# A change to a kernel

A Trainium2 kernel in raw Bass. Each change is traced through the code before it is run; then its result is given, and at the end why.

## The inputs

From the reference program:

~~~python
kernel_name = 'mk_flamingo_gated_d1_seqx_r4_439fe1'
~~~

The reference program's inputs, by name, type and shape:

~~~text
x: float32 [8, 256, 512]
ctx_2048: float32 [8, 256, 512]
g_xattn: float32 [1]
g_ffn: float32 [1]
L0_xattn_Wq: float32 [1024, 512]
L0_xattn_Wk: float32 [512, 128]
L0_xattn_Wv: float32 [512, 128]
L0_xattn_Wsk: float32 [512, 128]
L0_xattn_Wsv: float32 [512, 128]
L0_xattn_Wo: float32 [512, 512]
L0_ffn_w_router: float32 [512, 128]
L0_ffn_w_gate: float32 [512, 2048]
L0_ffn_w_up: float32 [512, 2048]
L0_ffn_w_down: float32 [256, 512]
L0_ffn_amplitudes: float32 [128, 8, 2]
L0_ffn_expert_scale: float32 [128]
L0_ffn_shared_w_gate: float32 [512, 512]
L0_ffn_shared_w_up: float32 [512, 512]
L0_ffn_shared_w_down: float32 [512, 512]
~~~

## The kernel

This version passes the check below. Parts that the changes do not touch are left out, as marked.

~~~python
from contextlib import ExitStack
import numpy as np
import concourse.bass as bass
from concourse import mybir
ALU = mybir.AluOpType
ACT = mybir.ActivationFunctionType
AX = mybir.AxisListType
F32 = mybir.dt.float32
F32R = mybir.dt.float32r
P = 128
B, T, HID = 8, 256, 512
H, HK = 32, 8
G = H // HK
D = HID // H
W = 64
NB = T // W
HC = HID // P
TB = T // P
NT = B * TB
UNITS = HK * NB
GROUPS = B * HK
LN_EPS = 1e-5
PASSES = (("hi", "hi"), ("lo", "hi"), ("hi", "lo"))
PARTS = len(PASSES)
DATA, FINE, TOP = W, W + PARTS * D, W + PARTS * D + 2
ROWS = TOP + 2
MASKED = -float(2.0 ** 100)
E, TOPK, KB, FI = 128, 4, 8, 256
FS = 512
FFN_EPS = 1e-8
NG = 4
GT = B * T // NG
TOK = B * T
NS, NE = FS // P, KB * FI // P
SHARED, SDOWN, EXPERT = 1, 1 + NS, 3 + NS
DOWN = EXPERT + NE
HALF = FI // P
TILES = GT // P
# ... lines 39 to 77 stand in the diff
    base = -(-nc.sbuf_base // 64) * 64
    KIB = 1024
    def at(name, where, shape, dt=F32):
        return nc.alloc_sbuf_tensor_at(name, shape, dt, offset=base + where)
    def ps(name, shape):
        return ctx.enter_context(nc.psum_tensor(name, shape, F32))
    def sem(name):
        return ctx.enter_context(nc.semaphore(name))
    WQ = {h: at(f"wq_{h}", n * 16 * KIB, [P, 2 * HC, HID], F32R) for n, h in enumerate(("hi", "lo"))}
    WKV = {h: at(f"wkv_{h}", (32 + n * 8) * KIB, [P, 4, HC, P], F32R) for n, h in enumerate(("hi", "lo"))}
    AT = {h: at(f"actT_{h}", (48 + n * 8) * KIB, [P, 2 * HC, T], F32R) for n, h in enumerate(("hi", "lo"))}
    QS = at("q_stack", 64 * KIB, [P, HK, 2, NB, 2 * W], F32R)
    KS = at("k_stack", 96 * KIB, [P, HK, 2, NB, 2 * W], F32R)
    Q = {h: at(f"qT_{h}", (128 + n * 4) * KIB, [P, 2, NB, 2, W], F32R) for n, h in enumerate(("hi", "lo"))}
# ... lines 92 to 98 stand in the diff
    OT = {h: at(f"oT_{h}", (184 + n * 4) * KIB, [P, TB, HC, P], F32R) for n, h in enumerate(("hi", "lo"))}
    O = at("o_rows", 192 * KIB, [P, TB, HID])
# ... lines 101 to 107 stand in the diff
    mixed, cB = big[:, 0:2, :], big[:, 2:4, :]
    SG = at("silu_gate", 96 * KIB, [P, 2, GT])
    logitsT = at("logitsT", 100 * KIB, [P, NG, GT])
    BS = at("basis", 100 * KIB, [P, 2, GT])
    PR_ = at("probs", 108 * KIB, [P, NT, E + 4])
# ... lines 113 to 127 left out
    ident = at("ident", 205 * KIB, [P, P])
    onehot, slopes = at("onehot", 205 * KIB + 512, [P, W]), at("slopes", 205 * KIB + 768, [P, HK, 2, 2])
    key_rows = at("key_rows", 206 * KIB, [P, 2, W])
# ... lines 131 to 137 left out
    gates, tg = little("gates", [P, 2]), little("tanh_gates", [P, 2])
    RI = little("inv_sums", [P, TB, G])
    amp, amp2, mix = little("amp", [P, KB, 2]), little("amp2", [P, KB]), little("mix", [P, KB])
    escale, mix_sum = little("escale", [P, 1]), little("mix_sum", [P, 1])
# ... lines 142 to 147 stand in the diff
    ST = ps("ps_scoresT", [P, 2, 2, 4 * W])
    POB = ps("ps_o", [P, 2, T])
    PNM = ps("ps_o_max", [P, 2, T])
    PO, PN, PM = POB[:, 0, :], PNM[:, 0, :], PNM[0:HK, 1, 0:P]
    PG = SA[:, :, :, :].rearrange("p s h n -> p s (h n)")
    PU = ST[:, :, :, :].rearrange("p s h n -> p s (h n)")
    PC = [POB[:, :, :].rearrange("p h n -> p (h n)"), PNM[:, :, :].rearrange("p h n -> p (h n)")]
    ident_in, consts_in, gates_in = sem("ident_in"), sem("consts_in"), sem("gates_in")
    ctx_in, x_in, x1_in = sem("ctx_in"), sem("x_in"), sem("x1_in")
    stage_in = [sem(f"stage_in{n}") for n in range(8)]
    weights_hi, weights_dve, weights_pool = sem("weights_hi"), sem("weights_dve"), sem("weights_pool")
    ones_set, tg_done, q_rows_set, k_rows_set = sem("ones_set"), sem("tg_done"), sem("q_rows_set"), sem("k_rows_set")
    dve_chain, pool_chain = sem("dve_chain"), sem("pool_chain")
    stats_done, rstd_done, xn_done = sem("stats_done"), sem("rstd_done"), sem("xn_done")
    prep_t, prep_hi = sem("prep_t"), sem("prep_hi")
# ... lines 163 to 169 stand in the diff
    oT_mm, oT_hi, wo_mm, x1_st, x1_ag, x1_rt, x1_n = (
        sem("oT_mm"), sem("oT_hi"), sem("wo_mm"), sem("x1_st"), sem("x1_ag"), sem("x1_rt"), sem("x1_n"))
    xT_mm, xT_hi, x1_kept, xT_kept = sem("xT_mm"), sem("xT_hi"), sem("x1_kept"), sem("xT_kept")
    xT_in = [sem(f"xT_in{q}") for q in range(NG - 1)]
# ... lines 174 to 184 left out
    x_t = a["x"].rearrange("b (t p) d -> p b t d", p=P)
# ... lines 186 to 193 left out
    halves = [kv_half(0), kv_half(1)]
# ... lines 195 to 199 left out
    FIRST_Q, FIRST_V, FIRST_O = 2, 2 + 2 * HC, 4 + 2 * HC
    BY_DVE = FIRST_V
# ... lines 202 to 205 left out
    def wait_split(eng, n):
        if n < BY_DVE:
            eng.wait_ge(weights_dve, n + 1)
        else:
            eng.wait_ge(weights_pool, n - BY_DVE + 1)
# ... lines 211 to 213 left out
    def passed(*job):
        return JOBS[job] + 1
    def tile_columns(i):
        src, t = i // TB, i % TB
# ... lines 218 to 227 left out
    def cols(w, n):
        return w.rearrange("(c p) n -> p c n", p=P)[:, :, n * P:(n + 1) * P]
# ... lines 230 to 245 left out
        return DL[h][:, s].rearrange("p (c j) n -> p c (j n)", c=HALF)
    def down_bank(t):
        return PJ[:, t % 2, :] if t // 2 % 2 == 0 else PC[t % 2]
# ... lines 249 to 258 stand in the diff
            dst = stage[:, n % 8, :]
# ... lines 260 to 303 stand in the diff
            for dst, src in zip(raw_places(idx), (first, second)):
# ... lines 305 to 355 stand in the diff
        load_shared(3)
        def spread_row(k):
            if k < 2:
# ... lines 359 to 385 left out
    def _(pool):
# ... lines 387 to 399 left out
        def x_roots(b):
            pool.wait_ge(stats_done, TB * (b + 1))
            inverse_roots(mv, ve, rstd, tmp, b).then_inc(rstd_done, 1)
        def x1_roots(b):
            pool.wait_ge(x1_ag, TB * (b + 1))
            inverse_roots(x1_mv, x1_ve, x1_rstd, x1_tmp, b).then_inc(x1_rt, 1)
        def weights_low(n):
            pool.wait_ge(weights_hi, n + 1)
            pool.tensor_tensor(halves[n][1]["lo"], staged(n), halves[n][1]["hi"].bitcast(F32),
                               ALU.subtract).then_inc(weights_pool, 1)
        def split_lo(idx):
            pool.wait_ge(w_hi, idx * 2 + 2)
            for src, hi, lo in zip(raw_places(idx), split_places("hi", idx), split_places("lo", idx)):
                pool.tensor_tensor(lo, src, hi.bitcast(F32), ALU.subtract).then_inc(w_lo, 1)
# ... lines 414 to 446 stand in the diff
            for t in range(NG):
                pool.wait_ge(basis_done, e * NG + t + 1)
                if e == 2 or e == 3:
                    pool.wait_ge(basis_done, (e - HALF) * NG + t + 1)
                dst = mixed[:, e % HALF, group_columns(t)]
# ... lines 452 to 458 left out
    def _(act):
        def weights_high(n):
            act.wait_ge(stage_in[n % 8], 16 * (n // 8) + 16)
            act.activation(halves[n][1]["hi"], staged(n), ACT.Copy).then_inc(weights_hi, 1)
        def key_rows_out(g):
            act.activation(KS[:, g].rearrange("p v j (s w) -> p v (j s) w", s=2),
                           key_rows[:].unsqueeze(2).broadcast_to([P, 2, NB * 2, W]), ACT.Copy).then_inc(k_rows_set, 1)
        def prep_high(b, i):
            act.wait_ge(prep_t, 4 * b + i + 1)
# ... lines 468 to 486 stand in the diff
            if j == 0 and g >= 2:
                act.wait_ge(pv_mm, g - 1)
# ... lines 489 to 492 left out
        def pv_out(n):
            act.wait_ge(pv_mm, n + 1)
            if n >= 1:
                act.wait_ge(o_turned, n)
            act.activation(OS[:], PO, ACT.Copy).then_inc(oT_out, 1)
# ... lines 498 to 502 left out
        def x_high(b, t):
            act.wait_ge(xT_mm, TB * b + t + 1)
            act.activation(xT_place("hi", b, t), chunks(PJ[:, bank("x", b, t), :]), ACT.Copy).then_inc(xT_hi, 1)
        def split_hi(idx, used=None):
# ... lines 507 to 511 left out
        def logits_high(q):
            act.wait_ge(router_mm, q + 1)
            act.activation(logitsT[:, q, :], PG[:, q % 2 if q < 3 else 0, :], ACT.Copy).then_inc(logits_out, 1)
        def silu(q):
            act.wait_ge(gate_mm, q + 1)
# ... lines 517 to 536 stand in the diff
        act.activation(tg[:], gates[:], ACT.Tanh).then_inc(tg_done, 1)
# ... lines 538 to 577 stand in the diff
            if q == 7:
                split_hi(SHARED + 2, (up_mm, used[0, 3] + 1))
            if q == 8:
                split_hi(SHARED + 3, (up_mm, used[1, 3] + 1))
# ... lines 582 to 594 left out
            act.activation(DL["hi"][:, t % 2], at_tile(hT, t), ACT.Copy).then_inc(sd_hi, 1)
# ... lines 596 to 630 left out
    def _(dve):
# ... lines 632 to 647 left out
        def weights_low(n):
            dve.wait_ge(weights_hi, n + 1)
            dve.tensor_tensor(halves[n][1]["lo"], staged(n), halves[n][1]["hi"].bitcast(F32),
                              ALU.subtract).then_inc(weights_dve, 1)
        def prep_low(b, i):
            dve.wait_ge(prep_hi, 4 * b + i + 1)
            dve.tensor_tensor(AT["lo"][tile_columns(i)], chunks(PJ[:, bank("prep", b, i), :]),
# ... lines 655 to 663 stand in the diff
            dve.tensor_tensor(Q["lo"][:, r // 2, :, r % 2, :],
                              PJ[:, bank("q", b, r), 0:T].rearrange("p (i w) -> p i w", i=NB),
                              Q["hi"][:, r // 2, :, r % 2, :].bitcast(F32), ALU.subtract).then_inc(pj_done, 1)
        def v_out(b):
            dve.wait_ge(v_mm, b + 1)
            dve.tensor_copy(VT[:, b % 2].rearrange("p j s w -> p s j w"),
                            PJ[:, bank("v", b, 0), :].rearrange("p (s j w) -> p s j w", s=2, j=NB)).then_inc(pj_done, 1)
# ... lines 671 to 674 left out
            dve.tensor_copy(VA[:, :, :, 0:D], PJ[:, bank("turn_v", b, 0), :].rearrange(
                "p (j g d) -> p j g d", j=NB, g=HK)).then_inc(pj_done, 1)
        def maxima(n):
# ... lines 678 to 681 left out
            keys = 4 * W if i else 2 * W
            dve.tensor_reduce(NM[:, g % 2].rearrange("p (a i) -> p a i", a=2)[:, :, i], SA[:, n % 2, :, 0:keys],
# ... lines 684 to 690 stand in the diff
            dve.wait_ge(o_turned, n + 1)
            v = PN.rearrange("p (t r e) -> p t r e", t=TB, r=G)
            dve.reciprocal(RI[:], v[:, :, :, D]).then_inc(inv_done, 1)
# ... lines 694 to 699 left out
        def rows_low(b, t):
            dve.wait_ge(oT_hi, TB * b + t + 1)
            dve.tensor_tensor(OT["lo"][:, t], chunks(PJ[:, bank("rows", b, t), :]),
                              OT["hi"][:, t].bitcast(F32), ALU.subtract).then_inc(pj_done, 1)
# ... lines 704 to 709 left out
            dve.scalar_tensor_tensor(out=X1[:, t, :], in0=PJ[:, bank("wo", b, t), :], scalar=tg[:, 0:1],
                                     in1=X1[:, t, :], op0=ALU.mult, op1=ALU.add).then_inc(pj_done, 1)
# ... lines 712 to 721 left out
        def x_low(b, t):
            dve.wait_ge(xT_hi, TB * b + t + 1)
            dve.tensor_tensor(xT_place("lo", b, t), chunks(PJ[:, bank("x", b, t), :]),
                              xT_place("hi", b, t).bitcast(F32), ALU.subtract).then_inc(pj_done, 1)
        def times(q, dst):
            dve.wait_ge(silu_done, q + 1)
            dve.wait_ge(up_mm, q + 1)
            return dve.tensor_tensor(dst, PU[:, q % 2, :], SG[:, q % 2, :], ALU.mult).then_inc(prod_done, 1)
        def shared_times(q):
            n, t = TILES_S[q]
# ... lines 732 to 790 stand in the diff
            link(dve.tensor_tensor(amp[:], amp[:], amp[:], ALU.mult))
            link(dve.tensor_tensor(amp2[:], amp[:, :, 0], amp[:, :, 1], ALU.add))
# ... lines 793 to 844 left out
            dve.tensor_tensor(DL["lo"][:, t % 2], at_tile(hT, t), DL["hi"][:, t % 2].bitcast(F32),
                              ALU.subtract).then_inc(sd_lo, 1)
# ... lines 847 to 870 left out
            dve.tensor_tensor(pair_part("lo", p % 2), pair_rows(p), pair_part("hi", p % 2).bitcast(F32),
                              ALU.subtract).then_inc(d_lo, 1)
# ... lines 873 to 885 left out
    def _(pe):
        def product(out, stat, mov, cs, before=None):
# ... lines 888 to 921 left out
        def queries(b, r):
            dst = take_bank("q", b, r)
            product(dst[:, 0:T], lambda h, c: WQ[h][:, c, r * P:(r + 1) * P], lambda h, c: AT[h][:, c, :], range(2 * HC),
                    (lambda c: wait_split(pe, FIRST_Q + c)) if b == 0 and r == 0 else None).then_inc(q_mm, 1)
        def turn_v(b):
            dst = take_bank("turn_v", b, 0)
            pe.wait_ge(pj_done, passed("v", b, 0))
            for j in range(NB):
                ins = pe.transpose(dst[:, j * P:(j + 1) * P], VT[:, b % 2, j].rearrange("p s w -> p (s w)"), ident[:])
            ins.then_inc(v_turned, 1)
        def scores(n):
# ... lines 933 to 940 stand in the diff
            keys = KS[0:TOP, g].rearrange("p v j n -> p (v j) n")[:, i:i + 3 * blocks - 2:3, :]
            for c in range(2):
                ins = pe.matmul(SA[:, n % 2, c, 0:blocks * 2 * W], QS[0:TOP, g, c, i, :], keys, start=True, stop=True)
            ins.then_inc(s_mm, 1)
        def turn_max(n):
# ... lines 946 to 953 stand in the diff
            g, j = divmod(u, NB)
            if j == 0:
                pe.wait_ge(max_in[g], 32 * (b + 1))
# ... lines 957 to 962 left out
        def times_v(n):
# ... lines 964 to 968 left out
            for j in range(NB):
                cols_j = min(2 * W, T - j * W)
                for r in range(G):
                    ins = pe.matmul(PO[32 * r:32 * r + 2 * D, j * W:j * W + cols_j], VA[:, j, g, :],
                                    PT[:, n % 2, 2 * j:2 * j + cols_j // W, r, :],
                                    start=j == 0, stop=j == NB - 1, skip_group_check=True)
            ins.then_inc(pv_mm, 1)
        def turn_o(n):
# ... lines 977 to 983 stand in the diff
        def turn_rows(b, t):
            dst = take_bank("rows", b, t)
            pe.wait_ge(o_done, HK * (b + 1))
# ... lines 987 to 989 left out
        def times_wo(b, t):
            dst = take_bank("wo", b, t)
            pe.wait_ge(pj_done, passed("rows", b, t))
            product(dst, lambda h, c: OT[h][:, t, c, :], lambda h, c: WO[h][:, c, :], range(HC)).then_inc(wo_mm, 1)
# ... lines 994 to 1028 left out
        def shared_gate_up(q):
            n, t = TILES_S[q]
            pe.wait_ge(w_lo, 2 * (SHARED + n) + 2)
            gate_up(q, (SHARED + n) % 2, t)
# ... lines 1033 to 1035 left out
        for src in range(2):
            ins = keys_values("k", 0, src, 0)
        ins.then_inc(k_mm, 1)
        for r in range(G):
            queries(0, r)
# ... lines 1041 to 1089 stand in the diff
                pe.wait_ge(pj_done, len(JOBS))
            if q >= 2:
                pe.wait_ge(logits_in, q - 1)
# ... lines 1093 to 1156 left out
    onehot, per_head = np.zeros((P, W), np.float32), np.zeros((P, H), np.float32)
# ... lines 1158 to 1185 left out
~~~

## The check

Each version is built for the chip and then run in the instruction-level simulator with its race detector on. The run must end, and the outputs must be finite and agree with the reference within bounds. A version can fail by a data race, a semaphore race, a deadlock, NaN or inf, wrong values, a read of memory that it has not written, or a refusal by the build. The simulator fills memory that was never written with NaN and refuses most reads of bytes that still belong to an earlier tile.

## Change 1, to the kernel above

~~~diff
--- before.py
+++ after.py
@@ -39,39 +39,40 @@
 PAIRS = NT // 2
 LAST = NE - 1
 SPILLED = B - 2
-LAG = 12
-NM_TURN, PV, PV_OUT, TURN_O, NORM = 6, LAG + 5, LAG + 6, LAG + 8, LAG + 9
-PREP, V_PROJ, K_PROJ, TURN_V = (0, 2, 4, 6), (8, 9), (10, 11), 14
-Q_PROJ, TURN_ROWS, TIMES_WO, TURN_X = (16, 20, 22, 25), (18, 19), (21, 23), (28, 29)
-STATS, NORMALISE = (12, 13), (15, 16)
-X1_ROOTS, X1_NORMALISE = 25, 27
-STACK_K = tuple(4 * g + LAG + 4 for g in range(HK))
-STACK_Q = tuple(max(4 * g + LAG + 4, 27 + g // 2) for g in range(HK))
+LAG = 14
+NM_TURN, PV, PV_OUT, TURN_O, NORM = 5, LAG + 5, LAG + 6, LAG + 9, LAG + 10
+TURNS_BETWEEN = (TURN_O - NM_TURN) // NB
+LOAD_ROWS, STATS, NORMALISE = -59, (-48, -47), (-38, -37)
+PREP, K_PROJ, Q_PROJ, V_PROJ = (-32, -31, -30, -29), (-27, -26), (-24, -22, -20, -18), (-4, -3)
+KEEP_K, KEEP_Q = K_PROJ[1] + 2, Q_PROJ[3] + 2
+TURN_V, TURN_ROWS, TIMES_WO, TURN_X = 16, (53, 54), (56, 58), (63, 64)
+LOAD_X1, X1_ROOTS, X1_NORMALISE, KEEP_X = 42, 59, (62, 63), 67
+PAIRED = HK // 2
+STACK_K = tuple(4 * g + LAG + 4 - UNITS for g in range(HK))
+STACK_Q = tuple(8 * p + LAG + 8 - UNITS for p in range(PAIRED))
 END = B * UNITS
-SLOTS = END + UNITS
+SLOTS = END + UNITS + 6
+def due(n, offset, first=0):
+    b, rest = divmod(n - offset, UNITS)
+    return b if rest == 0 and first <= b < B else None
+def group_due(n, offset):
+    g, rest = divmod(n - offset, NB)
+    return g if rest == 0 and 0 <= g < GROUPS else None
 TILES_S = [(n, t) for n in (0, 1) for t in range(3)] + [(0, 3), (1, 3)] + [(n, t) for n in (2, 3) for t in range(4)]
-ROUTER_AT = {0: 0, 2: 1, 4: 2, 30: 3}
-SHARED_AT = {13: 0, 15: 1, 19: 2, 22: 3, 25: 4, 27: 5}
+ROUTER_AT = {0: 0, 3: 1, 6: 2, 34: 3}
+SHARED_AT = {15: 0, 17: 1, 20: 2, 23: 3, 25: 4, 28: 5}
 FIRST_TILES = len(SHARED_AT)
 def projections():
     order = [("prep", 0, i) for i in range(4)] + [("k", 0, 0)] + [("q", 0, r) for r in range(G)] + [("v", 0, 0)]
+    order += [("prep", 1, i) for i in range(4)] + [("k", 1, 0)]
+    kinds = [("prep", PREP, 2), ("k", K_PROJ[1:], 2), ("q", Q_PROJ, 1), ("v", V_PROJ[1:], 1), ("turn_v", (TURN_V,), 0),
+             ("rows", TURN_ROWS, 0), ("wo", TIMES_WO, 0), ("x", TURN_X, 0)]
     for n in range(SLOTS):
-        b, s = divmod(n, UNITS)
-        if b + 1 < B:
-            if s in PREP:
-                order.append(("prep", b + 1, PREP.index(s)))
-            if s == V_PROJ[1]:
-                order.append(("v", b + 1, 0))
-            if s == K_PROJ[1]:
-                order.append(("k", b + 1, 0))
-            if s in Q_PROJ:
-                order.append(("q", b + 1, Q_PROJ.index(s)))
-        if b < B and s == TURN_V:
-            order.append(("turn_v", b, 0))
-        if b >= 1:
-            for name, at in (("rows", TURN_ROWS), ("wo", TIMES_WO), ("x", TURN_X)):
-                if s in at:
-                    order.append((name, b - 1, at.index(s)))
+        for kind, offsets, first in kinds:
+            for i, offset in enumerate(offsets):
+                b = due(n, offset, first)
+                if b is not None:
+                    order.append((kind, b, i))
     return {job: n for n, job in enumerate(order)}
 def build(nc, a, out):
     ctx = ExitStack()
@@ -92,7 +93,7 @@
     VT = at("vT", 136 * KIB, [P, 2, NB, 2, W])
     CTX = at("ctx_rows", 140 * KIB, [P, TB, HID])
     XN = at("xn_rows", 144 * KIB, [P, TB, HID])
-    K = {"hi": at("kT_hi", 148 * KIB, [P, 2, NB, 2, W], F32R), "lo": at("kT_lo", 208 * KIB, [P, 2, NB, 2, W], F32R)}
+    K = {h: at(f"kT_{h}", (148 + n * 2) * KIB, [P, NB, 2, W], F32R) for n, h in enumerate(("hi", "lo"))}
     WO = {h: at(f"wo_{h}", (152 + n * 8) * KIB, [P, HC, HID], F32R) for n, h in enumerate(("hi", "lo"))}
     PT = at("probsT", 168 * KIB, [P, 2, 2 * NB, G, W])
     stage = at("w_stage", 168 * KIB, [P, 8, HID])
@@ -101,7 +102,7 @@
     OS = at("oT_sums", 196 * KIB, [P, T])
     VA = at("v_ones", 197 * KIB, [P, NB, HK, 2 * D])
     X1 = at("x1_rows", 201 * KIB, [P, TB, HID])
-    NMT = {h: at(f"max_{h}", (212 + n) * KIB, [HK, 2, P], F32R) for n, h in enumerate(("hi", "lo"))}
+    NMT = {h: at(f"max_{h}", (212 + 2 * n) * KIB, [HK, 4, P], F32R) for n, h in enumerate(("hi", "lo"))}
     XT = {h: at(f"xnT_{h}", n * 32 * KIB, [P, HC, TOK], F32R) for n, h in enumerate(("hi", "lo"))}
     big = at("big", 64 * KIB, [P, 4, TOK])
     hT = big[:, :, :]
@@ -142,6 +143,8 @@
     per_tile = {n: little(n, [P, NT]) for n in ("row_max", "row_sum", "row_inv", "top_sum", "top_inv")}
     x1_kept_d = nc.dram_tensor("x1_kept", (B, T, HID), F32).ap().rearrange("b (t p) d -> p b t d", p=P)
     xT_kept_d = nc.dram_tensor("xT_kept", (SPILLED, 2, P, HC, T), F32).ap()
+    q_kept_d = nc.dram_tensor("q_kept", (2, HK, PARTS, D, 2 * NB * 2 * W), F32).ap()
+    k_kept_d = nc.dram_tensor("k_kept", (2, HK, PARTS, D, NB * 2 * W), F32).ap()
     c_rows = nc.dram_tensor("coeff_rows", (KB, TOK), F32).ap()
     PJ = ps("ps_proj", [P, 2, HID])
     SA = ps("ps_scores", [P, 2, 2, 4 * W])
@@ -163,7 +166,9 @@
     q_mm, k_mm, v_mm, q_hi, k_hi = sem("q_mm"), sem("k_mm"), sem("v_mm"), sem("q_hi"), sem("k_hi")
     pj_done = sem("pj_done")
     v_turned = sem("v_turned")
-    k_in, q_in, max_in = ([sem(f"{n}_in{g}") for g in range(HK)] for n in ("k", "q", "max"))
+    k_kept, q_kept = sem("k_kept"), sem("q_kept")
+    k_in, max_in = ([sem(f"{n}_in{g}") for g in range(HK)] for n in ("k", "max"))
+    q_in = [sem(f"q_in{p}") for p in range(PAIRED)]
     s_mm, max_done, nm_t, nm_hi, nm_lo = sem("s_mm"), sem("max_done"), sem("nm_t"), sem("nm_hi"), sem("nm_lo")
     st_mm, exp_done, pv_mm, oT_out, o_turned, inv_done, o_done = (
         sem("st_mm"), sem("exp_done"), sem("pv_mm"), sem("oT_out"), sem("o_turned"), sem("inv_done"), sem("o_done"))
@@ -249,10 +254,10 @@
     block = ctx.enter_context(nc.Block())
     @block.sync
     def _(sp):
+        sp.dma_start(XN[:], x_t[:, 0]).then_inc(x_in, 16)
+        sp.dma_start(ident[:], a["identity"]).then_inc(ident_in, 16)
         sp.dma_start(CTX[:], ctx_t[:, 0]).then_inc(ctx_in, 16)
-        sp.dma_start(ident[:], a["identity"]).then_inc(ident_in, 16)
-        sp.dma_start(XN[:], x_t[:, 0]).then_inc(x_in, 16)
-        for n in range(len(halves)):
+        def weight(n):
             if n >= 8:
                 wait_split(sp, n - 8)
             src = halves[n][0]
@@ -260,44 +265,43 @@
             if len(src.shape) == 3:
                 dst = chunks(dst)
             sp.dma_start(dst, src).then_inc(stage_in[n % 8], 16)
-            if n == 1:
-                for dst, src in ((onehot[:], a["onehot"]), (slopes[:], a["slopes"]), (key_rows[:], a["key_rows"])):
-                    sp.dma_start(dst, src).then_inc(consts_in, 16)
-            if n == 9:
-                for dst, src in ((gates[:, 0:1], a["g_xattn"].partition_broadcast(P)),
-                                 (gates[:, 1:2], a["g_ffn"].partition_broadcast(P)),
-                                 (amp[:], a["L0_ffn_amplitudes"]),
-                                 (escale[:], a["L0_ffn_expert_scale"].rearrange("(e o) -> e o", o=1))):
-                    sp.dma_start(dst, src).then_inc(gates_in, 16)
         def load_rows(b):
             sp.wait_ge(prep_t, 4 * b)
+            sp.dma_start(XN[:], x_t[:, b]).then_inc(x_in, 16)
             sp.dma_start(CTX[:], ctx_t[:, b]).then_inc(ctx_in, 16)
-            sp.dma_start(XN[:], x_t[:, b]).then_inc(x_in, 16)
+        def keep_k(b):
+            sp.wait_ge(pj_done, passed("k", b, 0))
+            for j, (_, part) in enumerate(PASSES):
+                sp.dma_start(k_kept_d[b % 2, :, j], K[part][:].rearrange("p j s w -> p (j s w)").bitcast(F32)
+                             ).then_inc(k_kept, 16)
+        def keep_q(b):
+            sp.wait_ge(pj_done, passed("q", b, G - 1))
+            for j, (part, _) in enumerate(PASSES):
+                sp.dma_start(q_kept_d[b % 2, :, j], Q[part][:].rearrange("p a i r w -> p (a i r w)").bitcast(F32)
+                             ).then_inc(q_kept, 16)
         def stack_k(b, g):
-            sp.wait_ge(pj_done, passed("k", b, 0))
+            sp.wait_ge(k_kept, 16 * PARTS * (b + 1))
             if b == 0:
                 sp.wait_ge(k_rows_set, g + 1)
             else:
                 sp.wait_ge(st_mm, (b - 1) * UNITS + NB * (g + 1))
-            for j, (_, part) in enumerate(PASSES):
-                src = K[part][g * D:(g + 1) * D, b % 2].rearrange("p j s w -> p (j s w)")
-                sp.dma_start(KS[DATA + j * D:DATA + (j + 1) * D, g].rearrange("p v j n -> p v (j n)").bitcast(F32),
-                             src.unsqueeze(1).broadcast_to([D, 2, NB * 2 * W]).bitcast(F32)).then_inc(k_in[g], 16)
-        def stack_q(b, g):
-            sp.wait_ge(pj_done, passed("q", b, G - 1))
+            rows = k_kept_d[b % 2, g].rearrange("j d n -> (j d) n")
+            sp.dma_start(KS[DATA:FINE, g].rearrange("p v j n -> p v (j n)").bitcast(F32),
+                         rows.unsqueeze(1).broadcast_to([PARTS * D, 2, NB * 2 * W])).then_inc(k_in[g], 16)
+        def stack_q(b, p):
+            gs = slice(2 * p, 2 * p + 2)
+            sp.wait_ge(q_kept, 16 * PARTS * (b + 1))
             if b == 0:
-                sp.wait_ge(q_rows_set, 2 * (g + 1))
+                sp.wait_ge(q_rows_set, 4 * (p + 1))
             else:
-                sp.wait_ge(st_mm, (b - 1) * UNITS + NB * (g + 1))
-            for j, (part, _) in enumerate(PASSES):
-                sp.dma_start(QS[DATA + j * D:DATA + (j + 1) * D, g].rearrange("p a i n -> p (a i n)").bitcast(F32),
-                             Q[part][g * D:(g + 1) * D].rearrange("p a i r w -> p (a i r w)").bitcast(F32)
-                             ).then_inc(q_in[g], 16)
+                sp.wait_ge(st_mm, (b - 1) * UNITS + 2 * NB * (p + 1))
+            sp.dma_start(QS[DATA:FINE, gs].rearrange("p g a i n -> p g (a i n)").bitcast(F32),
+                         q_kept_d[b % 2, gs].rearrange("g j d n -> (j d) g n")).then_inc(q_in[p], 16)
         def stack_max(n):
             sp.wait_ge(nm_lo, n + 1)
             for j, h in enumerate(("hi", "lo")):
                 sp.dma_start(QS[TOP + j:TOP + j + 1, n % HK].rearrange("p a i n -> p (a i) n").bitcast(F32),
-                             NMT[h][:, n % 2, :].bitcast(F32)).then_inc(max_in[n % HK], 16)
+                             NMT[h][:, n % 4, :].bitcast(F32)).then_inc(max_in[n % HK], 16)
         def load(idx, first, second):
             if idx >= 2:
                 sp.wait_ge(w_lo, (idx - 1) * 2)
@@ -305,51 +309,79 @@
                 sp.dma_start(dst.rearrange("p (c n) -> p c n", c=src.shape[1]), src).then_inc(raw_in[idx % 2], 16)
         def load_shared(n):
             load(SHARED + n, cols(a["L0_ffn_shared_w_gate"], n), cols(a["L0_ffn_shared_w_up"], n))
+        for n in range(FIRST_O):
+            weight(n)
+            if n == 1:
+                for dst, src in ((onehot[:], a["onehot"]), (slopes[:], a["slopes"]), (key_rows[:], a["key_rows"])):
+                    sp.dma_start(dst, src).then_inc(consts_in, 16)
         load_rows(1)
+        keep_k(0)
+        for n in range(FIRST_O, len(halves)):
+            weight(n)
         for g in range(HK):
             stack_k(0, g)
-            stack_q(0, g)
+        keep_q(0)
+        for p in range(PAIRED):
+            stack_q(0, p)
+        keep_k(1)
+        for dst, src in ((gates[:, 0:1], a["g_xattn"].partition_broadcast(P)),
+                         (gates[:, 1:2], a["g_ffn"].partition_broadcast(P)),
+                         (amp[:], a["L0_ffn_amplitudes"]),
+                         (escale[:], a["L0_ffn_expert_scale"].rearrange("(e o) -> e o", o=1))):
+            sp.dma_start(dst, src).then_inc(gates_in, 16)
         for n in range(SLOTS):
-            b, s = divmod(n, UNITS)
-            if n >= NM_TURN + 1 and (n - NM_TURN - 1) % NB == 0 and (n - NM_TURN - 1) // NB < GROUPS:
-                stack_max((n - NM_TURN - 1) // NB)
-            for at_slot, stack in ((STACK_K, stack_k), (STACK_Q, stack_q)):
-                for g in range(HK):
-                    if n >= at_slot[g] and (n - at_slot[g]) % UNITS == 0 and (n - at_slot[g]) // UNITS + 1 < B:
-                        stack((n - at_slot[g]) // UNITS + 1, g)
-            if s == PREP[3] + 2 and b + 2 < B:
-                load_rows(b + 2)
-            if b >= 1:
-                if s == 8:
-                    if b >= 2:
-                        sp.wait_ge(xT_mm, TB * (b - 1))
-                    sp.dma_start(X1[:], x_t[:, b - 1]).then_inc(x1_in, 16)
-                for t in range(TB):
-                    if s == TIMES_WO[t] + 2:
-                        sp.wait_ge(pj_done, passed("wo", b - 1, t))
-                        sp.dma_start(x1_kept_d[:, b - 1, t], X1[:, t, :]).then_inc(x1_kept, 16)
-            if b >= 2 and s == 0 and b - 2 < SPILLED:
-                sp.wait_ge(pj_done, passed("x", b - 2, TB - 1))
+            m = group_due(n, NM_TURN + 1)
+            if m is not None:
+                stack_max(m)
+            b = due(n, KEEP_K, 2)
+            if b is not None:
+                keep_k(b)
+            b = due(n, KEEP_Q, 1)
+            if b is not None:
+                keep_q(b)
+            for g in range(HK):
+                b = due(n, STACK_K[g], 1)
+                if b is not None:
+                    stack_k(b, g)
+            for p in range(PAIRED):
+                b = due(n, STACK_Q[p], 1)
+                if b is not None:
+                    stack_q(b, p)
+            b = due(n, LOAD_ROWS, 2)
+            if b is not None:
+                load_rows(b)
+            b = due(n, LOAD_X1)
+            if b is not None:
+                if b >= 1:
+                    sp.wait_ge(xT_mm, TB * b)
+                sp.dma_start(X1[:], x_t[:, b]).then_inc(x1_in, 16)
+            for t in range(TB):
+                b = due(n, TIMES_WO[t] + 2)
+                if b is not None:
+                    sp.wait_ge(pj_done, passed("wo", b, t))
+                    sp.dma_start(x1_kept_d[:, b, t], X1[:, t, :]).then_inc(x1_kept, 16)
+            b = due(n, KEEP_X)
+            if b is not None and b < SPILLED:
+                sp.wait_ge(pj_done, passed("x", b, TB - 1))
                 for j, h in enumerate(("hi", "lo")):
-                    sp.dma_start(xT_kept_d[b - 2, j].rearrange("p c n -> p (c n)"),
+                    sp.dma_start(xT_kept_d[b, j].rearrange("p c n -> p (c n)"),
                                  OT[h][:, :, :, :].rearrange("p t c n -> p (t c n)").bitcast(F32)).then_inc(xT_kept, 16)
-            if b == B - 1:
-                if s == 13:
-                    for g in range(HK):
-                        sp.wait_ge(q_in[g], 48 * B)
-                    router = cols(a["L0_ffn_w_router"], 0)
-                    load(0, router[:, 0:2], router[:, 2:4])
-                    load_shared(0)
-                if s >= 14 and s < 14 + SPILLED:
-                    m = s - 14
-                    sp.wait_ge(pj_done, passed("q", B - 1, G - 1))
-                    sp.wait_ge(xT_kept, 32 * (m + 1))
-                    for j, h in enumerate(("hi", "lo")):
-                        sp.dma_start(XT[h][:, :, m * T:(m + 1) * T].bitcast(F32), xT_kept_d[m, j]).then_inc(xT_in[m // 2], 16)
-                if s == 24:
-                    load_shared(1)
-                if s == 28:
-                    load_shared(2)
+            s = n - (END - UNITS)
+            if s == 1:
+                sp.wait_ge(q_kept, 16 * PARTS * B)
+                router = cols(a["L0_ffn_w_router"], 0)
+                load(0, router[:, 0:2], router[:, 2:4])
+                load_shared(0)
+            if 14 <= s < 14 + SPILLED:
+                m = s - 14
+                sp.wait_ge(pj_done, passed("v", B - 1, 0))
+                sp.wait_ge(xT_kept, 32 * (m + 1))
+                for j, h in enumerate(("hi", "lo")):
+                    sp.dma_start(XT[h][:, :, m * T:(m + 1) * T].bitcast(F32), xT_kept_d[m, j]).then_inc(xT_in[m // 2], 16)
+            if s == 24:
+                load_shared(1)
+            if s == 28:
+                load_shared(2)
         sp.wait_ge(xT_mm, NT)
         sp.wait_ge(x1_kept, 16 * NT)
         sp.dma_start(X[:, :, :].rearrange("p (b t) d -> p b t d", t=TB), x1_kept_d).then_inc(all_in, 16)
@@ -414,33 +446,37 @@
         link(pool.memset(half[:], -0.5))
         x_roots(0)
         pool.wait_ge(consts_in, 48)
-        for g in range(HK):
+        def query_rows(g):
             for c in range(2):
                 pool.tensor_tensor(QS[:, g, c].rearrange("p i (r w) -> p i r w", r=2),
                                    onehot[:].unsqueeze(1).unsqueeze(1).broadcast_to([P, NB, 2, W]),
                                    slopes[:, g, c].unsqueeze(1).unsqueeze(3).broadcast_to([P, NB, 2, W]),
                                    ALU.mult).then_inc(q_rows_set, 1)
-            if g == 3:
-                weights_low(FIRST_V)
-                weights_low(FIRST_V + 1)
+        for g in range(4):
+            query_rows(g)
+        weights_low(FIRST_V)
+        weights_low(FIRST_V + 1)
+        x_roots(1)
+        for g in range(4, HK):
+            query_rows(g)
         pool.memset(VA[:], 1.0).then_inc(ones_set, 1)
         for n in range(FIRST_O, len(halves)):
             weights_low(n)
-        x_roots(1)
         for n in range(SLOTS):
-            b, s = divmod(n, UNITS)
-            if s == STATS[1] + 1 and b + 2 < B:
-                x_roots(b + 2)
-            if b >= 1 and s == X1_ROOTS:
-                x1_roots(b - 1)
-            if b == B - 1:
-                if s == 19:
-                    split_lo(0)
-                if s == 21:
-                    split_lo(SHARED)
-                if s == 31:
-                    split_lo(SHARED + 1)
-            if b == B and s == LAG:
+            b = due(n, STATS[1] + 1, 2)
+            if b is not None:
+                x_roots(b)
+            b = due(n, X1_ROOTS)
+            if b is not None:
+                x1_roots(b)
+            s = n - (END - UNITS)
+            if s == 19:
+                split_lo(0)
+            if s == 21:
+                split_lo(SHARED)
+            if s == 31:
+                split_lo(SHARED + 1)
+            if n == END + LAG:
                 pool.wait_ge(st_mm, END)
                 pool.memset(PR_[:, :, E:E + 4], -5.0).then_inc(pads_set, 1)
         def add_up(e):
@@ -468,19 +504,20 @@
             act.activation(AT["hi"][tile_columns(i)], chunks(PJ[:, bank("prep", b, i), :]), ACT.Copy).then_inc(prep_hi, 1)
         def k_high(b):
             act.wait_ge(k_mm, b + 1)
-            act.activation(K["hi"][:, b % 2].rearrange("p j s w -> p s j w"),
+            if b >= 1:
+                act.wait_ge(k_kept, 16 * PARTS * b)
+            act.activation(K["hi"][:].rearrange("p j s w -> p s j w"),
                            PJ[:, bank("k", b, 0), :].rearrange("p (s j w) -> p s j w", s=2, j=NB),
                            ACT.Copy).then_inc(k_hi, 1)
         def q_high(b, r):
             if b >= 1 and r == 0:
-                for g in range(HK):
-                    act.wait_ge(q_in[g], 48 * b)
+                act.wait_ge(q_kept, 16 * PARTS * b)
             act.wait_ge(q_mm, G * b + r + 1)
             act.activation(Q["hi"][:, r // 2, :, r % 2, :],
                            PJ[:, bank("q", b, r), 0:T].rearrange("p (i w) -> p i w", i=NB), ACT.Copy).then_inc(q_hi, 1)
         def max_high(n):
             act.wait_ge(nm_t, n + 1)
-            act.activation(NMT["hi"][:, n % 2, :], PM, ACT.Copy).then_inc(nm_hi, 1)
+            act.activation(NMT["hi"][:, n % 4, :], PM, ACT.Copy).then_inc(nm_hi, 1)
         def exponentials(n):
             g, j = n // NB, n % NB
             act.wait_ge(st_mm, n + 1)
@@ -517,20 +554,28 @@
             if q >= 2:
                 act.wait_ge(prod_done, q - 1)
             act.activation(SG[:, q % 2, :], PG[:, q % 2, :], ACT.Silu).then_inc(silu_done, 1)
-        for n in range(2):
+        prep_high(0, 0)
+        prep_high(0, 1)
+        for n in range(3):
             weights_high(n)
+        prep_high(0, 2)
+        prep_high(0, 3)
+        for n in range(3, 7):
+            weights_high(n)
+        k_high(0)
+        for n in range(7, FIRST_V):
+            weights_high(n)
+        act.wait_ge(consts_in, 48)
+        for r in range(G):
+            key_rows_out(2 * r)
+            key_rows_out(2 * r + 1)
+            q_high(0, r)
+            if r == 1:
+                weights_high(FIRST_V)
+                weights_high(FIRST_V + 1)
         for i in range(4):
-            prep_high(0, i)
-        for n in range(2, FIRST_V):
-            weights_high(n)
-            if n == 2:
-                act.wait_ge(consts_in, 48)
-            key_rows_out(n - 2)
-        k_high(0)
-        weights_high(FIRST_V)
-        weights_high(FIRST_V + 1)
-        for r in range(G):
-            q_high(0, r)
+            prep_high(1, i)
+        k_high(1)
         for n in range(FIRST_O, len(halves)):
             weights_high(n)
         act.wait_ge(gates_in, 64)
@@ -538,40 +583,44 @@
         for n in range(BY_DVE, len(halves)):
             wait_split(act, n)
         for n in range(SLOTS):
-            b, s = divmod(n, UNITS)
-            if 0 <= s - 1 and b + 1 < B:
-                if s - 1 in PREP:
-                    prep_high(b + 1, PREP.index(s - 1))
-                if s - 1 == K_PROJ[1]:
-                    k_high(b + 1)
-                if s - 1 in Q_PROJ:
-                    q_high(b + 1, Q_PROJ.index(s - 1))
-            if b >= 1:
-                for t in range(TB):
-                    if s - 1 == TURN_ROWS[t]:
-                        rows_high(b - 1, t)
-                    if s - 1 == TURN_X[t]:
-                        x_high(b - 1, t)
+            for i in range(4):
+                b = due(n, PREP[i] + 1, 2)
+                if b is not None:
+                    prep_high(b, i)
+            b = due(n, K_PROJ[1] + 1, 2)
+            if b is not None:
+                k_high(b)
+            for i in range(G):
+                b = due(n, Q_PROJ[i] + 1, 1)
+                if b is not None:
+                    q_high(b, i)
+            for t in range(TB):
+                b = due(n, TURN_ROWS[t] + 1)
+                if b is not None:
+                    rows_high(b, t)
+                b = due(n, TURN_X[t] + 1)
+                if b is not None:
+                    x_high(b, t)
             if LAG <= n < END + LAG:
                 exponentials(n - LAG)
-            if n >= NM_TURN and (n - NM_TURN) % NB == 0 and (n - NM_TURN) // NB < GROUPS:
-                max_high((n - NM_TURN) // NB)
-            if n >= PV_OUT and (n - PV_OUT) % NB == 0 and (n - PV_OUT) // NB < GROUPS:
-                pv_out((n - PV_OUT) // NB)
-            if b == B - 1:
-                if s == 18:
-                    split_hi(0)
-                if s == 20:
-                    for g in range(HK):
-                        act.wait_ge(k_in[g], 48 * B)
-                    split_hi(SHARED)
-                if s == 30:
-                    split_hi(SHARED + 1)
-            if b == B:
-                if s - 1 in ROUTER_AT:
-                    logits_high(ROUTER_AT[s - 1])
-                if s - 1 in SHARED_AT:
-                    silu(SHARED_AT[s - 1])
+            m = group_due(n, NM_TURN)
+            if m is not None:
+                max_high(m)
+            m = group_due(n, PV_OUT)
+            if m is not None:
+                pv_out(m)
+            s = n - (END - UNITS)
+            if s == 18:
+                split_hi(0)
+            if s == 20:
+                act.wait_ge(k_kept, 16 * PARTS * B)
+                split_hi(SHARED)
+            if s == 30:
+                split_hi(SHARED + 1)
+            if n - 1 - END in ROUTER_AT:
+                logits_high(ROUTER_AT[n - 1 - END])
+            if n - 1 - END in SHARED_AT:
+                silu(SHARED_AT[n - 1 - END])
         used = {(n, t): q for q, (n, t) in enumerate(TILES_S)}
         for q in range(FIRST_TILES, len(TILES_S)):
             silu(q)
@@ -655,9 +704,9 @@
                               AT["hi"][tile_columns(i)].bitcast(F32), ALU.subtract).then_inc(pj_done, 1)
         def k_low(b):
             dve.wait_ge(k_hi, b + 1)
-            dve.tensor_tensor(K["lo"][:, b % 2].rearrange("p j s w -> p s j w"),
+            dve.tensor_tensor(K["lo"][:].rearrange("p j s w -> p s j w"),
                               PJ[:, bank("k", b, 0), :].rearrange("p (s j w) -> p s j w", s=2, j=NB),
-                              K["hi"][:, b % 2].bitcast(F32).rearrange("p j s w -> p s j w"), ALU.subtract
+                              K["hi"][:].bitcast(F32).rearrange("p j s w -> p s j w"), ALU.subtract
                               ).then_inc(pj_done, 1)
         def q_low(b, r):
             dve.wait_ge(q_hi, G * b + r + 1)
@@ -684,7 +733,7 @@
                               AX.X, ALU.max, negate=True).then_inc(max_done, 1)
         def max_low(n):
             dve.wait_ge(nm_hi, n + 1)
-            dve.tensor_tensor(NMT["lo"][:, n % 2, :], PM, NMT["hi"][:, n % 2, :].bitcast(F32),
+            dve.tensor_tensor(NMT["lo"][:, n % 4, :], PM, NMT["hi"][:, n % 4, :].bitcast(F32),
                               ALU.subtract).then_inc(nm_lo, 1)
         def norm(n):
             b, g = divmod(n, HK)
@@ -732,59 +781,79 @@
             times(q, hT[:, n, group_columns(t)])
         row_stats(0, 0)
         row_stats(0, 1)
+        prep_low(0, 0)
+        prep_low(0, 1)
+        weights_low(0)
         normalise(0, 0)
         normalise(0, 1)
-        weights_low(0)
         weights_low(1)
-        for i in range(4):
-            prep_low(0, i)
-        for n in range(2, BY_DVE):
+        weights_low(2)
+        prep_low(0, 2)
+        prep_low(0, 3)
+        for n in range(3, 7):
             weights_low(n)
         k_low(0)
+        for n in range(7, BY_DVE):
+            weights_low(n)
         for r in range(G):
             q_low(0, r)
+            if r == 1:
+                row_stats(1, 0)
+                row_stats(1, 1)
         v_out(0)
-        row_stats(1, 0)
-        row_stats(1, 1)
         normalise(1, 0)
         normalise(1, 1)
+        for i in range(4):
+            prep_low(1, i)
+        k_low(1)
         for n in range(SLOTS):
-            b, s = divmod(n, UNITS)
             if n < END:
                 maxima(n)
-            if b + 1 < B:
-                if s - 1 in PREP:
-                    prep_low(b + 1, PREP.index(s - 1))
-                if s - 1 == V_PROJ[1]:
-                    v_out(b + 1)
-                if s - 1 == K_PROJ[1]:
-                    k_low(b + 1)
-                if s - 1 in Q_PROJ:
-                    q_low(b + 1, Q_PROJ.index(s - 1))
-            if b < B and s - 1 == TURN_V:
+            for i in range(4):
+                b = due(n, PREP[i] + 1, 2)
+                if b is not None:
+                    prep_low(b, i)
+            b = due(n, K_PROJ[1] + 1, 2)
+            if b is not None:
+                k_low(b)
+            for i in range(G):
+                b = due(n, Q_PROJ[i] + 1, 1)
+                if b is not None:
+                    q_low(b, i)
+            b = due(n, V_PROJ[1] + 1, 1)
+            if b is not None:
+                v_out(b)
+            b = due(n, TURN_V + 1)
+            if b is not None:
                 v_turned_out(b)
-            if b >= 1:
-                for t in range(TB):
-                    if s - 1 == TURN_ROWS[t]:
-                        rows_low(b - 1, t)
-                    if s - 1 == TIMES_WO[t]:
-                        residual(b - 1, t)
-                    if s == X1_NORMALISE + t - 0:
-                        x1_normalise(b - 1, t)
-                    if s - 1 == TURN_X[t]:
-                        x_low(b - 1, t)
-            if n >= NM_TURN and (n - NM_TURN) % NB == 0 and (n - NM_TURN) // NB < GROUPS:
-                max_low((n - NM_TURN) // NB)
-            if n >= NORM and (n - NORM) % NB == 0 and (n - NORM) // NB < GROUPS:
-                norm((n - NORM) // NB)
-            if b + 2 < B:
-                for t in range(TB):
-                    if s == STATS[t]:
-                        row_stats(b + 2, t)
-                    if s == NORMALISE[t]:
-                        normalise(b + 2, t)
-            if b == B and s - 1 in SHARED_AT:
-                shared_times(SHARED_AT[s - 1])
+            for t in range(TB):
+                b = due(n, TURN_ROWS[t] + 1)
+                if b is not None:
+                    rows_low(b, t)
+                b = due(n, TIMES_WO[t] + 1)
+                if b is not None:
+                    residual(b, t)
+                b = due(n, TURN_X[t] + 1)
+                if b is not None:
+                    x_low(b, t)
+                b = due(n, X1_NORMALISE[t])
+                if b is not None:
+                    x1_normalise(b, t)
+            m = group_due(n, NM_TURN)
+            if m is not None:
+                max_low(m)
+            m = group_due(n, NORM)
+            if m is not None:
+                norm(m)
+            for t in range(TB):
+                b = due(n, STATS[t], 2)
+                if b is not None:
+                    row_stats(b, t)
+                b = due(n, NORMALISE[t], 2)
+                if b is not None:
+                    normalise(b, t)
+            if n - 1 - END in SHARED_AT:
+                shared_times(SHARED_AT[n - 1 - END])
         probs = PR_[:, :, 0:E]
         def mixture():
             dve.wait_ge(gates_in, 64)
@@ -933,8 +1002,8 @@
             b, u = divmod(n, UNITS)
             g, i = divmod(u, NB)
             if i == 0:
-                pe.wait_ge(k_in[g], 48 * (b + 1))
-                pe.wait_ge(q_in[g], 48 * (b + 1))
+                pe.wait_ge(k_in[g], 16 * (b + 1))
+                pe.wait_ge(q_in[g // 2], 16 * (b + 1))
             if n >= 2:
                 pe.wait_ge(max_done, n - 1)
             blocks = 2 if i else 1
@@ -946,8 +1015,8 @@
             pe.wait_ge(max_done, NB * (n + 1))
             if n >= 1:
                 pe.wait_ge(nm_lo, n)
-            if n >= 4:
-                pe.wait_ge(o_done, n - 3)
+            if n > TURNS_BETWEEN:
+                pe.wait_ge(o_done, n - TURNS_BETWEEN)
             pe.transpose(PM, NM[:, n % 2, :], ident[:]).then_inc(nm_t, 1)
         def scores_turned(n):
             b, u = divmod(n, UNITS)
@@ -977,7 +1046,7 @@
             pe.wait_ge(oT_out, n + 1)
             if n >= 1:
                 pe.wait_ge(o_done, n)
-            pe.wait_ge(nm_lo, min(n + 4, GROUPS))
+            pe.wait_ge(nm_lo, min(n + TURNS_BETWEEN + 1, GROUPS))
             for t in range(TB):
                 ins = pe.transpose(PN[:, t * P:(t + 1) * P], OS[:, t * P:(t + 1) * P], ident[:])
             ins.then_inc(o_turned, 1)
@@ -1041,49 +1110,67 @@
         for src in range(2):
             ins = keys_values("v", 0, src, FIRST_V)
         ins.then_inc(v_mm, 1)
+        for i in range(4):
+            prep(1, i)
+        for src in range(2):
+            ins = keys_values("k", 1, src, 0)
+        ins.then_inc(k_mm, 1)
         for n in range(SLOTS):
-            b, s = divmod(n, UNITS)
             if n < END:
                 scores(n)
             if LAG <= n < END + LAG:
                 scores_turned(n - LAG)
-            if n >= NM_TURN and (n - NM_TURN) % NB == 0 and (n - NM_TURN) // NB < GROUPS:
-                turn_max((n - NM_TURN) // NB)
-            if n >= PV and (n - PV) % NB == 0 and (n - PV) // NB < GROUPS:
-                times_v((n - PV) // NB)
-            if n >= TURN_O and (n - TURN_O) % NB == 0 and (n - TURN_O) // NB < GROUPS:
-                turn_o((n - TURN_O) // NB)
-            if b + 1 < B:
-                if s in PREP:
-                    prep(b + 1, PREP.index(s))
-                if s in V_PROJ:
-                    ins = keys_values("v", b + 1, V_PROJ.index(s), FIRST_V)
-                    if s == V_PROJ[1]:
+            m = group_due(n, NM_TURN)
+            if m is not None:
+                turn_max(m)
+            m = group_due(n, PV)
+            if m is not None:
+                times_v(m)
+            m = group_due(n, TURN_O)
+            if m is not None:
+                turn_o(m)
+            for i in range(4):
+                b = due(n, PREP[i], 2)
+                if b is not None:
+                    prep(b, i)
+            for src in range(2):
+                b = due(n, K_PROJ[src], 2)
+                if b is not None:
+                    ins = keys_values("k", b, src, 0)
+                    if src == 1:
+                        ins.then_inc(k_mm, 1)
+            for i in range(G):
+                b = due(n, Q_PROJ[i], 1)
+                if b is not None:
+                    queries(b, i)
+            for src in range(2):
+                b = due(n, V_PROJ[src], 1)
+                if b is not None:
+                    ins = keys_values("v", b, src, FIRST_V)
+                    if src == 1:
                         ins.then_inc(v_mm, 1)
-                if s in K_PROJ:
-                    ins = keys_values("k", b + 1, K_PROJ.index(s), 0)
-                    if s == K_PROJ[1]:
-                        ins.then_inc(k_mm, 1)
-                if s in Q_PROJ:
-                    queries(b + 1, Q_PROJ.index(s))
-            if b < B and s == TURN_V:
+            b = due(n, TURN_V)
+            if b is not None:
                 turn_v(b)
-            if b >= 1:
-                for t in range(TB):
-                    if s == TURN_ROWS[t]:
-                        turn_rows(b - 1, t)
-                    if s == TIMES_WO[t]:
-                        if b == 1 and t == 0:
-                            for m in range(FIRST_O, len(halves)):
-                                wait_split(pe, m)
-                        times_wo(b - 1, t)
-                    if s == TURN_X[t]:
-                        turn_x(b - 1, t)
-            if b == B:
-                if s in ROUTER_AT:
-                    router(ROUTER_AT[s])
-                if s in SHARED_AT:
-                    shared_gate_up(SHARED_AT[s])
+            for t in range(TB):
+                b = due(n, TURN_ROWS[t])
+                if b is not None:
+                    turn_rows(b, t)
+            for t in range(TB):
+                b = due(n, TIMES_WO[t])
+                if b is not None:
+                    if b == 0 and t == 0:
+                        for m in range(FIRST_O, len(halves)):
+                            wait_split(pe, m)
+                    times_wo(b, t)
+            for t in range(TB):
+                b = due(n, TURN_X[t])
+                if b is not None:
+                    turn_x(b, t)
+            if n - END in ROUTER_AT:
+                router(ROUTER_AT[n - END])
+            if n - END in SHARED_AT:
+                shared_gate_up(SHARED_AT[n - END])
         def turn_logits(q):
             pe.wait_ge(logits_out, q + 1)
             if q == 0:
~~~

### Trace

1. Hunks in order.
- Constants: LAG 12→14, new offsets, `due`/`group_due`; JOBS rebuilt.
- K: two [P, NB, 2, W] tiles at 148 and 150 KiB. NMT: four slots, at 212 and 214 KiB.
- New DRAM `q_kept_d`, `k_kept_d`; semaphores `k_kept`, `q_kept`; `q_in` per pair.
- Sync: startup reordered, `keep_k`/`keep_q`, stacks read DRAM, loop rewritten.
- Pool, ACT, DVE, PE: startup reordered, loops by `due`. `k_high`/`q_high` wait on the kept counts. `turn_max`/`turn_o` use TURNS_BETWEEN.

2. Space. K is 4·2·64·4 = 2 KiB each: 148–150 and 150–152; WO begins at 152. NMT is 4·128·4 = 2 KiB each: 212–214 and 214–216. The old lo tile ended at 214, so 214–216 is new ground. The places of the `little` tiles are not printed, so no overlap can be shown.

3. Does JOBS match the order of `pj_done` increments? Startup JOBS is prep0, k0, q0, v0, prep1, k1; DVE runs `prep_low(0,*)`, `k_low(0)`, `q_low`, `v_out(0)`, `prep_low(1,*)`, `k_low(1)`: equal. Residues mod 32: prep 0–3, k 6, q 8,10,12,14, turn_v 16, rows 21,22, wo 24,26, v 29, x 31,0. The one shared slot is 0 (prep 0 with x 1). PE runs prep before `turn_x`, DVE `prep_low` before `x_low`, and `kinds` lists prep first. Two-slot jobs (k 5–6, v 28–29) have no other job between them. Equal throughout.

4. AT has one buffer, and v now trails. For b, prep is at 32b−32, k −27/−26, q −24..−18, v −4/−3; prep(b+1) is at 32b. `prep_high` waits for `prep_t`, whose transpose follows the v matmuls on PE, and the Trainium skill's TensorE page says matmuls complete in program order. At startup PE runs `keys_values("v", 0, ...)` before `prep(1, i)`. Safe.

5. PNM is one bank shared by PM and PN. TURN_O = 23, NM_TURN = 5, TURNS_BETWEEN = 4. `turn_max(n)` at 4n+5 follows turn_o(m) with 4m+23 < 4n+5, so m ≤ n−5: `o_done` n−4 is right. `turn_o(n)` at 4n+23 follows turn_max up to n+4: `nm_lo` n+5 is right. So ACT's `max_high` cannot overlap DVE's PN reads. Cycle? `norm(n-5)` is at DVE slot 4n+4, before `max_low(n)` at 4n+5; no cycle.

6. Can NMT slot n%4 be overwritten while DMA n−4 reads it? `turn_max(n)` in slot 4n+5 comes after `scores_turned(4n-9)`, which lies in group n−3; by then PE has passed `max_in` for group n−4. `nm_t` hands that order to ACT, `nm_hi` to DVE. The group n−3 DMA uses another slot. Closed.

7. K reuse. `keep_k(b)` issues three DMAs, 48 on `k_kept`. `k_high(b)` waits for 48b before writing hi; `k_low` follows through `k_hi`. DRAM slot b%2: the last reader is stack_k(b,7) at 32b+14, and PE waits `k_in[7]` at 32b+28. keep_k(b+2), at 32b+40, waits on `pj_done` from PE work at 32b+38. Ordered. For Q, `q_high(b,0)` waits 48b; stack_q(b,3) is at 32b+14 and `q_in[3]` is awaited at PE 32b+24, while keep_q(b+2) is at 32b+48. Ordered. Counts are full totals, and the next increments issue behind sync's first wait for the count and depend on ACT's.

8. Shapes. Q flattens to 1024 elements, matching 2·NB·2·W; K to 512. `"g j d n -> (j d) g n"` merges (j stride 16 rows), giving [48, 2, 1024] like the target; FINE−DATA = 48. The keep DMAs pair a DRAM [8, 16, n] with an SBUF [128, n]. Does the builder accept it? `stack_max` already pairs [1, 8, 128] with [8, 128], so equal rank is not demanded. Partition p = 16g+d visits the same order. If the builder split the SBUF side into (g, d), the DMA page warns that partition steps outside dim 0 mis-address on the chip; the printed AP itself is [128, n] with partitions leading. How the builder matches the two is not shown.

9. KS/QS reuse. stack_k(b,g) at 32b+4g−14 needs `st_mm` (b−1)·32+4g+4, produced at 32b+4g−15. stack_q(b,p) at 32b+8p−10 needs the count from 32b+8p−11, covering both groups. For b = 0, `q_rows_set` 4(p+1) covers two groups of two increments. Scores wait for one DMA's 16 on each semaphore: correct.

10. Sync's loop as a possible deadlock. stack_max at 4m+6 awaits DVE 4m+5; keep_k −24 awaits −25; keep_q −16 awaits −17; load_rows(b) at 32b−59 awaits prep at 32b−61; LOAD_X1 at 32b+42 awaits turn_x at 32b+32. KEEP_X at 67 awaits x_low at 65. All earlier slots.

11. Startup cycle? ACT `weights_high(FIRST_V)` waits behind `q_high(0,1)`, which needs DVE-split weights only. `row_stats(1)` needs `load_rows(1)`, behind weights up to 11, whose `wait_split(sp, n - 8)` needs 0..3. Pool's `x_roots(1)` then feeds `normalise(1)`. `k_high(1)` needs `keep_k(0)`, issued before weight 12. DVE now runs `prep_low(0,0)` before `normalise(0,0)`; this is safe if tiles 0–1 are context, but `prep`'s source lines are left out.

12. Same-slot tightness: `turn_x(b,1)` shares slot 32b+64 and needs the bank of wo or x released two jobs earlier. The latest possible is DVE x at the same slot, whose `maxima` needs `scores`, issued earlier in that PE slot, and an `nm_t` count from an earlier slot. No cycle.

13. Tail. Router load at n=225 awaits `q_kept` 384; keep_q(7) is at 208. XT loads from 238 await v of batch 7 (slot 221), the last AT/WKV use. `split_hi(SHARED)` swaps `k_in` for `k_kept` 384, enough since only `keep_k` reads K now. logitsT at 100 KiB covers KS groups 1–2, last read at slot 249; the first write is at 257. PU reuses ST from 271; the last scores_turned is 269. SLOTS 294 covers router 3 at 290 and logits at 291. turn_rows at 53 follows norm at 52; the next batch's first norm is at 56.

14. No fault follows from printed lines. The riskiest new access is the rewrite of K and Q while their DRAM copies are in flight, closed by `act.wait_ge(k_kept, 16 * PARTS * b)` and its q twin. Remaining doubt lies in the unseen `prep` source, the `little` addresses and the keep DMA shapes. The forecast is a pass.

Verdict before the run: it passes the check (chance of passing: 75 in 100).

### Result

The version passed the check. It also gave the right result on a Trainium2 chip.

## Why change 1 passed

A near version failed with a data race:

~~~text
RaceCondition: Single-core race (core 0)
WRITE(max_hi_74) without proper synchronization with prior op READ(max_hi_74) that updates max_in0 to 16, but this WRITE only waited on max_in0 >= 0. The prior op is SDMA packets on HWDGE queue of SP (qSPDynamicHW) engines 0,1,2,3,4,5,6,7 (#51 on engine 0).
Prior Instruction I-216 :  SP DMACopy wait:S[nm_lo]>=1 out=[dt.float32@q_stack_55_set+933888:[[8192, 1], [128, 8], [1, 128]]] in=[dt.float32@max_hi_74_set:[[256, 8], [1, 1], [1, 128]]] queue=qSPDynamicHW mode=Copy oob_is_err=True cce_op=AluOpType.bypass single_packet=False ant_dge_precooked=False  update:S[max_in0]+=16
[cut]
~~~

From that version to this one:

~~~diff
--- before.py
+++ after.py
@@ -103,5 +103,5 @@
     VA = at("v_ones", 197 * KIB, [P, NB, HK, 2 * D])
     X1 = at("x1_rows", 201 * KIB, [P, TB, HID])
-    NMT = {h: at(f"max_{h}", (212 + n) * KIB, [HK, 2, P], F32R) for n, h in enumerate(("hi", "lo"))}
+    NMT = {h: at(f"max_{h}", (212 + 2 * n) * KIB, [HK, 4, P], F32R) for n, h in enumerate(("hi", "lo"))}
     XT = {h: at(f"xnT_{h}", n * 32 * KIB, [P, HC, TOK], F32R) for n, h in enumerate(("hi", "lo"))}
     big = at("big", 64 * KIB, [P, 4, TOK])
@@ -302,5 +302,5 @@
             for j, h in enumerate(("hi", "lo")):
                 sp.dma_start(QS[TOP + j:TOP + j + 1, n % HK].rearrange("p a i n -> p (a i) n").bitcast(F32),
-                             NMT[h][:, n % 2, :].bitcast(F32)).then_inc(max_in[n % HK], 16)
+                             NMT[h][:, n % 4, :].bitcast(F32)).then_inc(max_in[n % HK], 16)
         def load(idx, first, second):
             if idx >= 2:
@@ -518,5 +518,5 @@
         def max_high(n):
             act.wait_ge(nm_t, n + 1)
-            act.activation(NMT["hi"][:, n % 2, :], PM, ACT.Copy).then_inc(nm_hi, 1)
+            act.activation(NMT["hi"][:, n % 4, :], PM, ACT.Copy).then_inc(nm_hi, 1)
         def exponentials(n):
             g, j = n // NB, n % NB
@@ -734,5 +734,5 @@
         def max_low(n):
             dve.wait_ge(nm_hi, n + 1)
-            dve.tensor_tensor(NMT["lo"][:, n % 2, :], PM, NMT["hi"][:, n % 2, :].bitcast(F32),
+            dve.tensor_tensor(NMT["lo"][:, n % 4, :], PM, NMT["hi"][:, n % 4, :].bitcast(F32),
                               ALU.subtract).then_inc(nm_lo, 1)
         def norm(n):
~~~

The easiest place to break is the slot of `NMT`, which `max_high(n)` rewrites while an earlier `stack_max` DMA may still read it. No printed ACT line waits on `max_in`. The only print of that wait is on PE, in `scores_turned`: `pe.wait_ge(max_in[g], 32 * (b + 1))`, which reaches ACT through `nm_t`.

With LAG 14 and NM_TURN 5, `turn_max(n)` stands in slot 4n+5, and group m's wait in slot 4m+14. So by `turn_max(n)` PE has passed group n-3, but not n-2.

Four slots (`n % 4`) reuse group n-4's slot, so the completed DMA is covered. `max_low(n)` follows through `nm_hi`.

With `n % 2` the slot belongs to group n-2. For n = 2 the write stands in slot 13 and the wait on group 0 in slot 14. That fits the message: a READ by I-216 that takes `max_in0` to 16, and a WRITE that "only waited on max_in0 >= 0" (likely `max_high(2)`).

The old kernel was safe with two slots: with 12 and 6, slot 4m+12 is at most 4n+6 for m = n-2.

The rule comes from code and message; the DMA skill page agrees that only the full semaphore count shows that a DMA is done.

The trace in hindsight. The forecast was right. Step 6 decided it: `scores_turned(4n-9)` lies in group n-3, so slot n-4 is free; recounted, this holds, and PE has passed group n-3's wait as well. Step 14 ranked the K and Q copies as riskiest, whereas the near version's run points at `NMT`.

Step 12 is false in "needs the bank of wo or x released two jobs earlier": for b = 5 the job two back is `("v", 7, 0)`, in slot 221, just before x(5,0) and x(5,1); the bank helper is left out, so the bank itself is likely. Its conclusion stands. Step 13's "only `keep_k` reads K now" is loose: `k_low` also reads `K["hi"]`, but `keep_k` waits for it through `pj_done`, so the swap to `k_kept` is still enough.

The pass settles steps 2, 8 and 11 for the checker: the `little` addresses, the keep DMA shapes and the `prep` order rested on left-out lines or guesses. The chip result is also right.

To carry over. When a pipeline's lag or turn offsets change, recount for each rotating buffer which earlier DMA's completion wait has reached the writer by the rewrite, and compare that distance with the number of slots.
